# A change to a kernel

A Trainium2 kernel in raw Bass. Each change is traced through the code before it is run; then its result is given, and at the end why.

## The inputs

From the reference program:

~~~python
kernel_name = 'mk_macaron_d2_jaxref_r8_3252b5'
~~~

The reference program's inputs, by name, type and shape:

~~~text
L0_attn_x: float32 [16, 256, 128]
L0_attn_w_qkv: float32 [384, 128]
L0_attn_w_gated: float32 [128, 128]
L0_attn_w_proj: float32 [128, 128]
L0_attn_gn_weight: float32 [128]
L0_attn_gn_bias: float32 [128]
L0_ffn_rW1: float32 [128, 512]
L0_ffn_rb1: float32 [512]
L0_ffn_rW2: float32 [512, 512]
L0_ffn_rb2: float32 [512]
L0_ffn_rW3: float32 [512, 8]
L0_ffn_rb3: float32 [8]
L0_ffn_eW1: float32 [8, 128, 512]
L0_ffn_eb1: float32 [8, 512]
L0_ffn_eW2: float32 [8, 512, 128]
L0_ffn_eb2: float32 [8, 128]
L1_attn_w_qkv: float32 [384, 128]
L1_attn_w_proj: float32 [128, 128]
L1_attn_b_proj: float32 [128]
L1_ffn_wq: float32 [128, 128]
L1_ffn_wk: float32 [128, 128]
L1_ffn_wv: float32 [128, 128]
L1_ffn_wp: float32 [128, 128]
L1_ffn_wo: float32 [128, 128]
L1_ffn_ln1_g: float32 [128]
L1_ffn_ln1_b: float32 [128]
L1_ffn_ln2_g: float32 [128]
L1_ffn_ln2_b: float32 [128]
L1_ffn_sel_w: float32 [128, 32]
L1_ffn_keys: float32 [32, 128, 128]
L1_ffn_values: float32 [32, 128, 128]
~~~

## The kernel

This version passes the check below. Parts that the changes do not touch are left out, as marked.

~~~python
from contextlib import ExitStack
import numpy as np
import concourse.bass as bass
from concourse import mybir
F32 = mybir.dt.float32
F32R = mybir.dt.float32r
BF16 = mybir.dt.bfloat16
U32 = mybir.dt.uint32
ALU = mybir.AluOpType
ACT = mybir.ActivationFunctionType
AX = mybir.AxisListType
P = 128
B, T, C = 16, 256, 128
TT = T // P
H, HD = 16, 8
QUAD = 4
# ... lines 17 to 21 left out
ROWS = 96
# ... lines 23 to 27 left out
        self.psum, self.filled, self.emptied, self.per, self.banks = psum, filled, emptied, per, banks
    def nth(self, item, k):
        return item[0] * self.per + k + 1
    def bank(self, item, k):
        return self.psum[:, (item[1] * self.per + k) % self.banks, :]
# ... lines 33 to 42 left out
    def sb(self, name, shape, dt=F32):
        return self.ctx.enter_context(self.nc.sbuf_tensor(f"{self.tag}_{name}", shape, dt))
# ... lines 45 to 61 left out
def is_first(s, at=0):
    return isinstance(s, int) and s == at
def within(s, first, last):
    return not isinstance(s, int) or first <= s <= last
def before(item, n=1):
# ... lines 67 to 69 left out
def routed_ffn(nc, tag, x_sb, k, w):
    G, GT, NB = B // 2, 4, 2
    S = E0 * CAP
    SW, NW = 2 * CAP, E0 // 2
    W = GT * P
    x_g = x_sb[:, :, :].rearrange("p (g t) c -> p g t c", t=GT)
    with ExitStack() as ctx:
# ... lines 77 to 82 left out
        xt = a.sb("xt", [P, W])
# ... lines 84 to 277 left out
        def _(act):
# ... lines 279 to 288 left out
            def take_x(it):
                act.wait_ge(ra.filled, ra.nth(it, 0))
                nc.scalar.activation(xt_hi[:, :], ra.bank(it, 0), ACT.Copy)
                nc.scalar.activation(xt[:, :], ra.bank(it, 0), ACT.Copy).then_inc(ra.emptied, 1)
# ... lines 293 to 298 left out
            def step(it, inner=False):
# ... lines 300 to 306 left out
                if e:
                    act.wait_ge(ea.filled, ea.nth(e, 0))
                    nc.scalar.activation(xd[:, :, 0, :], ea.bank(e, 0)[:, 0:S].rearrange("p (e s) -> p e s", e=E0),
                                         ACT.Copy).then_inc(ea.emptied, 1)
# ... lines 311 to 330 left out
                if e:
                    act.wait_ge(ea.filled, ea.nth(e, 6))
                    nc.scalar.activation(eos[0:SW, 0, :, :].rearrange("p v c -> p (v c)"), ea.bank(e, 6)[0:SW, :],
                                         ACT.Copy).then_inc(ea.emptied, 1)
                    for t in (0, 2):
                        act.wait_ge(ea.filled, ea.nth(e, 7 + t // 2))
                        nc.scalar.activation(gts[0:SW, t, :, :].rearrange("p v c -> p (v c)"),
                                             ea.bank(e, 7 + t // 2)[0:SW, :], ACT.Copy).then_inc(ea.emptied, 1)
# ... lines 339 to 347 left out
            if w.load is not None:
                for hi, full in ((w.rw1_hi[:, :], w.rw1[:, :]), (w.rw2_hi[:, :, :], w.rw2[:, :, :])):
                    nc.scalar.activation(hi, full, ACT.Copy).then_inc(w.router_hi_ready, 1)
            steps(act, 0, G, step, lead=1, trail=2)
        @block.vector
        def _(dve):
# ... lines 354 to 364 left out
            def ln_apply(it):
                i = it[0]
                dve.wait_ge(ln_rstd, i + 1)
                for t in range(GT):
                    nc.vector.tensor_scalar(xn[:, it[1], t, :], x_g[:, i, t, :], mv[:, t, 0:1], rstd[:, t:t + 1],
                                            ALU.subtract, ALU.mult).then_inc(xn_ready, 1)
# ... lines 371 to 389 left out
            def softmax_divide(it):
# ... lines 391 to 398 left out
                nc.vector.tensor_tensor(sc[:, :, :], ex[:, :, :], den[:, :].unsqueeze(2).to_broadcast([P, GT, E0]),
                                        ALU.mult).then_inc(sc_ready, 1)
# ... lines 401 to 458 left out
            def residual(it):
                dve.wait_ge(ev.filled, ev.nth(it, 9))
                xs = x_g[:, it[0], :, :].rearrange("p t c -> p (t c)")
                nc.vector.scalar_tensor_tensor(xs, ev.bank(it, 9), 0.5, xs, ALU.mult, ALU.add)\
                    .then_inc(ev.emptied, 1)
            def step(it, inner=False):
# ... lines 465 to 467 left out
                if is_first(it[0]):
                    ln_measure(it)
                    ln_apply(it)
                    nc.vector.memset(eos[64:ROWS, :, :, :].rearrange("p b v c -> p (b v c)"), 0.0).then_inc(padded, 1)
                    nc.vector.memset(gts[64:ROWS, :, :, :].rearrange("p t v c -> p (t v c)"), 0.0).then_inc(padded, 1)
                    dve.wait_ge(w.router_loaded, w.router_count)
                    if w.load is not None:
                        for n, (lo, full, hi) in enumerate(((w.rw1_lo[:, :], w.rw1[:, :], w.rw1_hi[:, :]),
# ... lines 476 to 518 left out
                if is_first(it[0]):
# ... lines 520 to 525 left out
        def _(pool):
# ... lines 527 to 531 left out
            def weigh(it):
                pool.wait_ge(d_ready, it[0] + 1)
                nc.gpsimd.tensor_tensor(g[:, it[1], :, :], d[:, it[1], :, :],
                                        sc[:, :, :].rearrange("p t e -> p (t e)").unsqueeze(2)
                                        .to_broadcast([P, GT * E0, CAP]), ALU.mult).then_inc(g_ready, 1)
            def rest_of_x(it):
                pool.wait_ge(ra.emptied, ra.done(it, 0))
                nc.gpsimd.tensor_tensor(xt_lo[:, :], xt[:, :], xt_hi[:, :], ALU.subtract).then_inc(xt_ready, 1)
# ... lines 540 to 544 left out
            def step(it, inner=False):
                s = it[0]
                if is_first(s):
# ... lines 548 to 563 left out
        self.psum, self.filled, self.emptied, self.banks = psum, filled, emptied, banks
# ... lines 565 to 576 left out
    def bank(self, it, name):
        return self.psum[:, self._place(it, name)[1] % self.banks, :]
    def done(self, it, name):
        return self.nth(it, name) + self.banks
class Pipeline:
# ... lines 582 to 589 left out
    def attend(it):
        return before(it, 2) if within(it[0], 2, B + 1) else None
    @staticmethod
    def finish(it):
        return before(it, 3) if within(it[0], 3, B + 2) else None
    @staticmethod
    def run(eng, step):
        steps(eng, 0, Pipeline.LAST, step, lead=3, trail=3)
def heads_of(v):
    def at(vm, par, t):
        whole = vm[:, par, t, :, :]
        return bass.AP(whole.tensor, whole.offset, [list(whole.ap[0]), [C + HD, QUAD], [QUAD * HD, H // QUAD], [1, HD]])
    return at(*v)
STACKED = 16 * 2 * len(RUNS)
def slots_of(part, run, each, n):
    return bass.AP(part.tensor, part.offset, [[each, run], [H * n, HD], [1, H * n]])
def stack_parts(sp, parts, scratch, qs, ks, parts_ready, bounced, stacked, passed, sr):
    def step(it, inner=False):
        i, par = it
        if not is_first(i):
# ... lines 610 to 614 left out
        if not is_first(i) and not is_first(i, 1):
            sp.wait_ge(sr.filled, (i - 1) * H)
            sp.sem_inc(passed, 1)
        sp.wait_ge(bounced, i * 16 + 16)
        for first, run in RUNS:
            for dst, which, part, each in ((qs, 0, QSLOT[first], 0), (ks, 1, 0, 2 * P * T)):
                slots = slots_of(scratch[par, 2 * part + which], run, each, T)
                sp.dma_start(dst[first * HD:(first + run) * HD, par, :, :].rearrange("s h t -> s (h t)"), slots)\
                    .then_inc(stacked, 16)
    steps(sp, 0, B - 1, step, lead=2, trail=2)
    sp.wait_ge(stacked, B * STACKED)
def retention(nc, tag, x_sb, k, io):
    x_b = x_sb[:, :, :].rearrange("p (b t) c -> p b t c", t=TT)
    AB = 4
    LAG = 2
    with ExitStack() as ctx:
        a = Pool_(nc, ctx, tag)
        w0, wp = a.sb("w0", [P, 6, C]), a.sb("wp", [P, C])
        rope, decay, group = a.sb("rope", [P, 4, T]), a.sb("decay", [P, H, T + P]), a.sb("group", [P, P])
        gnw, gnb = a.sb("gnw", [P, 1]), a.sb("gnb", [P, 1])
        stats, mv = a.sb("stats", [P, TT, 6]), a.sb("mv", [P, TT, 2])
        veps, rstd = a.sb("veps", [P, TT]), a.sb("rstd", [P, TT])
        xn = a.sb("xn", [P, TT, C])
        xt = a.sb("xt", [P, T])
        qp, kp = a.sb("qp", [P, 2, T]), a.sb("kp", [P, 2, T])
        qk, rest = a.sb("qk", [P, 2, T]), a.sb("rest", [P, 2, T])
        parts = a.sb("parts", [P, 2, 3, 2, T], BF16)
        qs, ks = k.qs, k.ks
        scratch = nc.dram_tensor(f"{tag}_scratch", (2, 6, P, T), BF16, kind="Internal").ap()
        vm = a.sb("vm", [P, 2, TT, QUAD, C])
# ... lines 645 to 651 stand in the diff
        yn = a.sb("yn", [P, T])
        gated = a.sb("gated", [P, T])
# ... lines 654 to 660 stand in the diff
         y_veps, y_rstd, ga_ready, nb_ready, yn_ready, gated_ready, x_done, passed, decay_loaded) = [a.sem(n) for n in (
             "loaded", "vm_zero", "ln_stats", "ln_aggr", "ln_veps", "ln_rstd", "xn_ready", "qp_turned", "kp_turned",
             "qk_ready", "part1", "rest1", "part2", "parts_ready", "bounced", "stacked", "eg1", "eg2", "one_ready", "silu_ready",
             "av_done", "y_stats", "y_aggr", "dm_ready", "qv_ready", "y_veps", "y_rstd", "ga_ready", "nb_ready",
# ... lines 665 to 669 left out
        def _(sp):
            for dst, src in ((w0[:, :, :], io["w0"].rearrange("p (n c) -> p n c", c=C)), (rope[:, :, :], io["rope"]),
# ... lines 672 to 674 left out
            sp.dma_start(decay[:, :, :], io["decay"]).then_inc(decay_loaded, 16)
            stack_parts(sp, parts, scratch, qs, ks, parts_ready, bounced, stacked, passed, sr)
        @block.tensor
        def _(pe):
            def fill(it, name):
                pe.wait_ge(desk.emptied, desk.nth(it, name))
                return desk.bank(it, name)
            def attend_scores(it, n):
                h = (n % QUAD) * QUAD + n // QUAD
                pe.wait_ge(sr.emptied, sr.nth(it, n))
                out = sr.bank(it, n)
                nc.tensor.matmul(out[:, 0:T], ks[:, it[1], h, 0:P], qs[:, it[1], h, :], start=True, stop=True)
                nc.tensor.matmul(out[:, T:T + P], ks[:, it[1], h, P:T], qs[:, it[1], h, P:T], start=True,
                                 stop=True).then_inc(sr.filled, 1)
            def attend_values(it, n):
# ... lines 690 to 702 stand in the diff
                if n == 2 and prep:
                    out = fill(it, "v")
                    for t in range(TT):
# ... lines 706 to 719 stand in the diff
                        mm = nc.tensor.matmul(out[:, t * P:(t + 1) * P], gated[:, t * P:(t + 1) * P], wp[:, :],
                                              start=True, stop=True)
                    mm.then_inc(desk.filled, 1)
                if n == 11 and new:
                    pe.wait_ge(xn_ready, new[0] * TT + TT)
                    out = fill(it, "xt")
# ... lines 726 to 742 stand in the diff
                    pe.wait_ge(stacked, b[0] * STACKED + STACKED)
                    if not is_first(b[0]) and not is_first(b[0], 1):
                        pe.wait_ge(yn_ready, b[0] - 1)
                for n in range(H):
# ... lines 747 to 757 stand in the diff
        def _(act):
            act.sem_inc(desk.emptied, 2)
            def taken(it, name):
                act.wait_ge(desk.filled, desk.nth(it, name))
# ... lines 762 to 770 stand in the diff
                        act.wait_ge(vm_zero, 1)
                    for t in range(TT):
                        last = nc.scalar.activation(
# ... lines 774 to 779 stand in the diff
                if prep:
                    bank = taken(it, "g")
                    if not is_first(prep[0]):
                        act.wait_ge(silu_ready, prep[0])
                    nc.scalar.activation(gate[:, :], bank[:, 0:T], ACT.Copy)
                    nc.scalar.activation(eg[:, :], bank[:, 0:T], ACT.Exp, scale=-1.0).then_inc(desk.emptied, 1)
                if end:
                    bank = taken(it, "o")
                    if not is_first(end[0]):
                        act.wait_ge(x_done, end[0])
                    nc.scalar.activation(ob[:, :, :].rearrange("p t c -> p (t c)"), bank[:, 0:T], ACT.Copy)\
                        .then_inc(desk.emptied, 1)
                if new:
                    bank = taken(it, "xt")
                    nc.scalar.activation(xt[:, :], bank[:, 0:T], ACT.Copy).then_inc(desk.emptied, 1)
                    for name, dst in (("q", qp), ("k", kp)):
                        bank = taken(it, name)
                        if not is_first(new[0]):
                            act.wait_ge(qk_ready, new[0] * 2)
                        nc.scalar.activation(dst[:, :, :].rearrange("p u t -> p (u t)"), bank, ACT.Copy)\
                            .then_inc(desk.emptied, 1)
            Pipeline.run(act, step)
        @block.vector
        def _(dve):
            dve.sem_inc(sr.emptied, AB)
            nc.vector.memset(one[:, :], 1.0).then_inc(one_ready, 1)
            def turn(it, new, name):
                src, turned, u = (qp, qp_turned, 0) if name == "q" else (kp, kp_turned, 2)
                dve.wait_ge(desk.emptied, desk.done(it, name))
                nc.vector.tensor_tensor(src[:, :, :], src[:, :, :], rope[:, u:u + 2, :], ALU.mult).then_inc(turned, 1)
            def small(it, n):
# ... lines 811 to 828 stand in the diff
                        nc.vector.scalar_tensor_tensor(nb[:, :], mean[:, :], ga[:, 0:1], gnb[:, :], ALU.mult,
                                                       ALU.subtract).then_inc(nb_ready, 1)
                        dve.wait_ge(nb_ready, b + 1)
                        nc.vector.tensor_scalar(yn[:, :], y_ps[:, par, 0:T], ga[:, 0:1], nb[:, 0:1], ALU.mult,
# ... lines 833 to 835 left out
                        nc.vector.tensor_tensor(gated[:, :], yn[:, :], silu[:, par, :], ALU.mult)\
                            .then_inc(gated_ready, 1)
                if prep:
                    b, par = prep
                    if n == 1:
                        if not is_first(b) and not is_first(b, 1):
                            dve.wait_ge(bounced, b * 16 - 16)
                        dve.wait_ge(qk_ready, b * 2 + 2)
                        nc.vector.tensor_copy(parts[:, par, 0, :, :], qk[:, :, :]).then_inc(part1, 1)
                    if n == 3:
                        dve.wait_ge(rest1, b + 1)
                        nc.vector.tensor_copy(parts[:, par, 1, :, :], rest[:, :, :]).then_inc(part2, 1)
                    if n == 10:
                        dve.wait_ge(eg1, b + 1)
                        nc.vector.reciprocal(eg[:, :], eg[:, :]).then_inc(eg2, 1)
                if new:
                    b = new[0]
                    if n == 5:
                        for t in range(TT):
                            nc.vector.bn_stats(stats[:, t, :], x_b[:, b, t, :]).then_inc(ln_stats, 1)
                        dve.wait_ge(ln_stats, b * TT + TT)
                        nc.vector.memset(k.idle, 0.0)
# ... lines 858 to 864 stand in the diff
                                                    ALU.subtract, ALU.mult).then_inc(xn_ready, 1)
                        if is_first(b):
                            nc.vector.memset(vm[:, :, :, :, :].rearrange("p a b c d -> p (a b c d)"), 0.0)\
                                .then_inc(vm_zero, 1)
                            dve.wait_ge(loaded, LOADS)
                    if n == 14:
                        turn(it, new, "q")
                    if n == 15:
                        turn(it, new, "k")
# ... lines 874 to 889 stand in the diff
                    small(it, n)
            dve.wait_ge(k.loaded, k.loaded_count)
            Pipeline.run(dve, step)
        @block.gpsimd
        def _(pool):
            def step(it, inner=False):
                new, prep, end = Pipeline.start(it), Pipeline.prepare(it), Pipeline.finish(it)
                if prep:
                    b, par = prep
                    pool.wait_ge(part1, b + 1)
                    nc.gpsimd.tensor_tensor(rest[:, :, :], qk[:, :, :], parts[:, par, 0, :, :], ALU.subtract)\
# ... lines 901 to 904 left out
                if end:
                    b = end[0]
                    pool.wait_ge(desk.emptied, desk.done(it, "gv"))
# ... lines 908 to 911 left out
                if new:
                    b = new[0]
# ... lines 914 to 917 left out
                if prep:
                    b, par = prep
# ... lines 920 to 922 left out
                if end:
                    b = end[0]
                    pool.wait_ge(desk.emptied, desk.done(it, "o"))
                    nc.gpsimd.tensor_tensor(x_b[:, b, :, :], x_b[:, b, :, :], ob[:, :, :], ALU.add).then_inc(x_done, 1)
                if prep:
                    b, par = prep
                    pool.wait_ge(eg2, b + 1)
                    if not is_first(b) and not is_first(b, 1):
                        pool.wait_ge(gated_ready, b - 1)
                    nc.gpsimd.tensor_tensor(silu[:, par, :], gate[:, :], eg[:, :], ALU.mult).then_inc(silu_ready, 1)
                if new:
                    b = new[0]
                    for u, (src, turned) in enumerate(((qp, qp_turned), (kp, kp_turned))):
                        pool.wait_ge(turned, b + 1)
                        nc.gpsimd.tensor_tensor(qk[:, u, :], src[:, 0, :], src[:, 1, :], ALU.add).then_inc(qk_ready, 1)
            pool.wait_ge(k.loaded, k.loaded_count)
            pool.wait_ge(one_ready, 1)
            Pipeline.run(pool, step)
def head_at(hs):
    return (hs % QUAD) * QUAD + hs // QUAD
def positions_weights(nc, a, io, w):
    w.selw, w.ln = a.sb("selw", [P, E1]), a.sb("ln", [P, 4])
    w.ws = a.sb("ws", [ROWS, 2, H, C], BF16)
# ... lines 946 to 949 left out
    def load(sp):
# ... lines 951 to 957 left out
        for first, run in RUNS:
            for u in range(2):
                sp.dma_start(w.ws[first * HD:(first + run) * HD, u, :, :].rearrange("s h f -> s (h f)"),
# ... lines 961 to 992 left out
def softmax_attention(nc, tag, x_sb, k, io, w=None, x2t_all=None, gates=None):
    rel = w is not None
    x_b = x_sb[:, :, :].rearrange("p (b t) c -> p b t c", t=TT)
    SB = 2 if rel else 4
    NR, RRS, AHEAD, RAW = 16, 8, 5, 4
    TURN = 2 if rel else 3
    VALUES = TURN + 5
    with ExitStack() as ctx:
# ... lines 1001 to 1004 left out
        xn, xt = a.sb("xn", [P, TT, C]), a.sb("xt", [P, T])
        qk, rest = a.sb("qk", [P, 2, T]), a.sb("rest", [P, 2, T])
        parts = a.sb("parts", [P, 2, 3, 2, T], BF16)
        qs, ks = k.qs, k.ks
        scratch = nc.dram_tensor(f"{tag}_scratch", (2, 6, P, T), BF16, kind="Internal").ap()
        vm = a.sb("vm", [P, 2, TT, QUAD, C])
        nm = a.sb("nm", [P, SB, 2])
        zs = a.sb("zs", [P, 2, TT, H])
        pr = a.sb("pr", [P, 4, 2, T])
        pts = a.sb("pts", [P, 2, TT, QUAD, T])
        rz, rz8, rzb = a.sb("rz", [P, TT, H]), a.sb("rz8", [P, TT, H, HD]), a.sb("rzb", [P, T])
        yn, ob = a.sb("yn", [P, T]), a.sb("ob", [P, TT, C])
        if rel:
# ... lines 1018 to 1027 left out
            x2s = xt
# ... lines 1029 to 1033 left out
        sr = Ring(a.ps("sr", [P, SB, 512]), a.sem("sr_filled"), a.sem("sr_emptied"), NR, SB)
        tr = [Ring(a.ps(f"tr{e}", [P, 1, 512]), a.sem(f"tr{e}_filled"), a.sem(f"tr{e}_emptied"), NR // 2, 1)
              for e in range(2)]
        y_ps = a.ps("y", [P, 512])
        desk = Desk(a.ps("desk", [P, 1, 512]), a.sem("desk_filled"), a.sem("desk_emptied"),
                    [("rz", 3), ("v", 1), ("o", 3)] + ([("x2t", 3), ("sel", 3)] if rel else []) +
                    [("xt", 0), ("qk", 0)], 1)
        if rel:
            ur = Ring(a.ps("ur", [P, 2, 512]), a.sem("ur_filled"), a.sem("ur_emptied"), H, 2)
        names = ("loaded wq_scaled vm_zero ln_stats ln_aggr ln_veps ln_rstd xn_ready part1 rest1 part2 parts_ready "
                 "bounced stacked passed nm_ready av_done rz_ready rz8_ready yn_ready bias_added x_done").split()
        (loaded, wq_scaled, vm_zero, ln_stats, ln_aggr, ln_veps, ln_rstd, xn_ready, part1, rest1, part2, parts_ready,
         bounced, stacked, passed, nm_ready, av_done, rz_ready, rz8_ready, yn_ready, bias_added, x_done) = [
# ... lines 1047 to 1053 left out
        attend, finish, prep, new = Pipeline.attend, Pipeline.finish, Pipeline.prepare, Pipeline.start
        def turning(it, n):
            if n >= TURN:
                return (attend(it), n - TURN)
            return (finish(it), NR - TURN + n)
        def relating(it, n, ahead=AHEAD):
            if n + ahead < NR:
# ... lines 1061 to 1067 stand in the diff
        @block.sync
        def _(sp):
            sp.dma_start(wq[:, :, :], io["w4" if rel else "w5"].rearrange("p (n c) -> p n c", c=C)).then_inc(loaded, 16)
            sp.dma_start(wo[:, :], io["w4p" if rel else "w5p"]).then_inc(loaded, 16)
            if rel:
# ... lines 1073 to 1079 left out
            stack_parts(sp, parts, scratch, qs, ks, parts_ready, bounced, stacked, passed, sr)
        @block.tensor
        def _(pe):
            def fill(it, name):
                pe.wait_ge(desk.emptied, desk.nth(it, name))
                return desk.bank(it, name)
            def relate(b, hs):
# ... lines 1087 to 1091 left out
                for u in range(2):
                    mm = nc.tensor.matmul(out[:, u * T:(u + 1) * T], w.ws[:, u, h, :], qs[:, b[1], h, :],
                                          start=True, stop=True)
                mm.then_inc(ur.filled, 1)
            def scores(b, n):
                r, jj, t = n // QUAD, n // 2 % 2, n % 2
                pe.wait_ge(sr.emptied, sr.nth(b, n))
                if rel and t == 0:
                    pe.wait_ge(rr_lo_ready, b[0] * H + n + 2)
                for x in range(2):
                    h = (2 * jj + x) * QUAD + r
                    out = sr.bank(b, n)[:, x * T:(x + 1) * T]
                    mm = nc.tensor.matmul(out, qs[:, b[1], h, t * P:(t + 1) * P], ks[:, b[1], h, :],
                                          start=True, stop=not rel)
                    if rel:
                        at = (slice(None), (n - t + x) % RRS, slice(t * P, (t + 1) * P))
# ... lines 1108 to 1110 left out
                mm.then_inc(sr.filled, 1)
            def turn_round(b, n):
                ring = tr[n % 2]
                pe.wait_ge(ring.emptied, ring.nth(b, n // 2))
                pe.wait_ge(sr.emptied, sr.done(b, n))
# ... lines 1116 to 1121 left out
            def values(b, r):
# ... lines 1123 to 1126 left out
                for st in range(TT):
                    for j in range(QUAD):
                        q = slice(j * QUAD * HD, (j + 1) * QUAD * HD)
                        mm = nc.tensor.matmul(y_ps[q, 0:T], vm[:, b[1], st, r, q], pts[:, r % 2, st, j, :],
                                              start=(r == 0 and st == 0), stop=(r == QUAD - 1 and st == TT - 1),
                                              skip_group_check=True)
                mm.then_inc(av_done, 1)
            def small(it, n):
                b, e = new(it), finish(it)
                if n == 3 and e:
                    pe.wait_ge(rz8_ready, e[0] + 1)
                    out = fill(it, "rz")
# ... lines 1139 to 1142 left out
                if n == VALUES - 3 and prep(it):
                    out = fill(it, "v")
                    for t in range(TT):
                        mm = nc.tensor.matmul(out[:, t * P:(t + 1) * P], xt[:, t * P:(t + 1) * P], wq[:, 2, :],
                                              start=True, stop=True)
                    mm.then_inc(desk.filled, 1)
                if n == VALUES - 1 and e:
                    out = fill(it, "o")
# ... lines 1151 to 1155 left out
                if rel and n == 10 and e:
                    out = fill(it, "x2t")
# ... lines 1158 to 1161 left out
                if rel and n == 12 and e:
                    out = fill(it, "sel")
# ... lines 1164 to 1167 left out
                if n == 13 and b:
                    pe.wait_ge(xn_ready, b[0] * TT + TT)
                    out = fill(it, "xt")
# ... lines 1171 to 1173 left out
                if n == 15 and b:
                    if is_first(b[0]):
                        pe.wait_ge(loaded, LOADS)
                        pe.wait_ge(wq_scaled, 1)
                    out = fill(it, "qk")
                    for u in range(2):
                        mm = nc.tensor.matmul(out[:, u * T:(u + 1) * T], wq[:, u, :], xt[:, :], start=True, stop=True)
                    mm.then_inc(desk.filled, 1)
            def step(it, inner=False):
                if attend(it) and is_first(attend(it)[0]):
# ... lines 1184 to 1186 left out
                for n in range(NR):
# ... lines 1188 to 1192 left out
                    if attend(it):
                        if n == 0 and not rel:
                            pe.wait_ge(stacked, attend(it)[0] * STACKED + STACKED)
                        scores(attend(it), n)
# ... lines 1197 to 1199 left out
                    for r in range(QUAD):
                        at = VALUES + r * QUAD
                        if n == at and attend(it):
                            values(attend(it), r)
                        if n == at - NR and finish(it):
                            values(finish(it), r)
            pe.wait_ge(k.loaded, k.loaded_count)
            Pipeline.run(pe, step)
        def take_turned(eng, b, n, copy):
# ... lines 1209 to 1211 left out
            if n % QUAD < 2 and (r >= 2 or later_than(b, 1)):
                eng.wait_ge(av_done, b[0] * QUAD + r - 1)
# ... lines 1214 to 1216 left out
        def _(act):
            act.sem_inc(desk.emptied, 1)
            act.sem_inc(tr[1].emptied, 1)
            act.sem_inc(sr.emptied, SB)
            def copy(dst, src_):
                return nc.scalar.activation(dst, src_, ACT.Copy)
            def taken(it, name):
                act.wait_ge(desk.filled, desk.nth(it, name))
                return desk.bank(it, name)
            def exponentials(b, n):
# ... lines 1227 to 1232 left out
                for x in range(2):
                    h = head_at(hs + x)
                    last = nc.scalar.activation(pr[:, n % 4, x, :], sr.bank(b, n)[:, x * T:(x + 1) * T], ACT.Exp,
                                                bias=nm[:, n % SB, x:x + 1], accum_out=zs[:, b[1], t, h:h + 1])
                last.then_inc(sr.emptied, 1)
            def small(it, n):
# ... lines 1239 to 1242 left out
                if n == VALUES - 3 and p:
# ... lines 1244 to 1246 left out
                    if not is_first(p[0]) and not is_first(p[0], 1):
                        act.wait_ge(av_done, (p[0] - 1) * QUAD)
# ... lines 1249 to 1277 left out
                if n == 15 and b:
# ... lines 1279 to 1281 left out
                    copy(qk[:, :, :].rearrange("p u t -> p (u t)"), bank).then_inc(desk.emptied, 1)
            def round_terms(b, hs):
                act.wait_ge(rr_ready, b[0] * H + hs + 1)
                if hs % 2 == 0 and (hs >= RRS or later_than(b, 1)):
                    act.wait_ge(sr.filled, b[0] * NR + hs + 2 - RRS)
                nc.scalar.activation(rr_hi[:, hs % RRS, :], rr[:, hs % RAW, :], ACT.Copy).then_inc(rr_hi_ready, 1)
# ... lines 1288 to 1303 left out
        def _(dve):
# ... lines 1305 to 1315 left out
            def normalise(dst, value, mv_, rstd_, ready):
                for t in range(TT):
                    nc.vector.tensor_scalar(dst(t), value(t), mv_[:, t, 0:1], rstd_[:, t:t + 1], ALU.subtract,
                                            ALU.mult).then_inc(ready, 1)
            def once():
# ... lines 1321 to 1323 left out
                nc.vector.memset(vm[:, :, :, :, :].rearrange("p a b c d -> p (a b c d)"), 0.0).then_inc(vm_zero, 1)
# ... lines 1325 to 1328 left out
            def maxima(b, n):
                dve.wait_ge(sr.filled, sr.nth(b, n))
                nc.vector.tensor_reduce(nm[:, n % SB, :], sr.bank(b, n).rearrange("p (x s) -> p x s", x=2), AX.X,
                                        ALU.max, negate=True).then_inc(nm_ready, 1)
            def rotate(b, hs):
                dve.wait_ge(ur.filled, ur.nth(b, hs))
                if hs >= 2 or later_than(b, 1):
                    dve.wait_ge(rr_ready, b[0] * H + hs - 1)
                nc.vector.tensor_tensor(tmp[:, hs % 2, :, :], ur.bank(b, hs).rearrange("p (u t) -> p u t", u=2),
                                        turn[:, :, :], ALU.mult).then_inc(ur.emptied, 1)
# ... lines 1339 to 1376 left out
            def small(it, n):
                b, p, e = new(it), prep(it), finish(it)
                if e:
                    i, par = e
                    if n == 1:
                        dve.wait_ge(sr.emptied, sr.done(e, NR - 1))
# ... lines 1383 to 1386 left out
                    if n == VALUES - 3:
                        dve.wait_ge(av_done, (i + 1) * QUAD)
                        dve.wait_ge(desk.emptied, desk.done(it, "rz"))
                        nc.vector.tensor_tensor(yn[:, :], y_ps[:, 0:T], rzb[:, :], ALU.mult).then_inc(yn_ready, 1)
# ... lines 1391 to 1403 left out
                if p:
                    i, par = p
                    if n == 1:
                        if not is_first(i) and not is_first(i, 1):
                            dve.wait_ge(bounced, i * 16 - 16)
                        dve.wait_ge(desk.emptied, desk.done(before(it), "qk"))
                        nc.vector.tensor_copy(parts[:, par, 0, :, :], qk[:, :, :]).then_inc(part1, 1)
# ... lines 1411 to 1445 left out
        def _(pool):
# ... lines 1447 to 1451 left out
            def add_forms(b, hs):
                if hs >= RAW or later_than(b, 1):
                    pool.wait_ge(rr_lo_ready, b[0] * H + hs + 1 - RAW)
# ... lines 1455 to 1457 left out
            def rest_of_terms(b, hs):
                pool.wait_ge(rr_hi_ready, b[0] * H + hs + 1)
                nc.gpsimd.tensor_tensor(rr_lo[:, hs % RRS, :], rr[:, hs % RAW, :], rr_hi[:, hs % RRS, :], ALU.subtract)\
                    .then_inc(rr_lo_ready, 1)
            def small(it, n):
                b, p, e = new(it), prep(it), finish(it)
                if p:
                    i, par = p
                    if n == 1:
                        pool.wait_ge(part1, i + 1)
                        nc.gpsimd.tensor_tensor(rest[:, :, :], qk[:, :, :], parts[:, par, 0, :, :], ALU.subtract)\
# ... lines 1469 to 1501 left out
            Pipeline.run(pool, step)
def mixture(nc, tag, x_sb, k, w, x2t, gates):
    G, GT = 8, 4
    HB, OB = 4, 4
    LAG = 2
    CHUNK = 8
    with ExitStack() as ctx:
# ... lines 1509 to 1523 left out
        def _(pe):
            def hidden(it, e):
                g, par = it
                if is_first(g) and e % CHUNK == 0:
# ... lines 1528 to 1543 left out
            def step(it, inner=False):
                for e in range(E1 + LAG):
                    if e < E1:
                        hidden(it, e)
                    if e >= LAG:
                        output(it, e - LAG)
            steps(pe, 0, G - 1, step)
        @block.scalar
        def _(act):
            act.sem_inc(hr.emptied, HB)
            def split_x(it):
                nc.scalar.activation(x_hi[:, it[1], :], x2_g[:, it[0], :], ACT.Copy).then_inc(x_hi_ready, 1)
# ... lines 1556 to 1563 left out
            for c in range(0, E1, CHUNK):
                nc.scalar.activation(keys_hi[:, c:c + CHUNK, :], w.keys[:, c:c + CHUNK, :], ACT.Copy)\
# ... lines 1566 to 1568 left out
        def _(dve):
            dve.sem_inc(our.emptied, OB)
            def step(it, inner=False):
# ... lines 1572 to 1574 left out
                for e in range(E1):
                    dve.wait_ge(our.filled, our.nth(it, e))
                    for t in range(GT):
                        out = our.bank(it, e)[:, t * P:(t + 1) * P]
                        if e == 0:
                            last = nc.vector.tensor_scalar(acc[:, t, :], out, gg[:, t, e:e + 1], None, ALU.mult)
                        else:
                            if t == 0:
                                dve.wait_ge(our.emptied, our.done(it, e - 1))
                            last = nc.vector.scalar_tensor_tensor(acc[:, t, :], out, gg[:, t, e:e + 1], acc[:, t, :],
                                                                  ALU.mult, ALU.add)
                    last.then_inc(our.emptied, 1)
                dve.wait_ge(our.emptied, our.done(it, E1 - 1))
                nc.vector.scalar_tensor_tensor(x_g[:, g, :, :], acc[:, :, :], 0.5, x_g[:, g, :, :], ALU.mult, ALU.add)
            dve.wait_ge(w.experts_loaded, w.experts_count)
            for n, c in enumerate(range(0, E1, CHUNK)):
# ... lines 1591 to 1604 left out
def constants(nc, a, cst):
# ... lines 1606 to 1618 left out
    k.qs, k.ks = a.sb("qs", [ROWS, 2, H, T], BF16), a.sb("ks", [ROWS, 2, H, T], BF16)
    return k
def load_x(nc, k, x, x_sb, ws):
    with ExitStack() as ctx:
        a = Pool_(nc, ctx, "load")
        x_in, table_in, zeroed = a.sem("x_in"), a.sem("table_in"), a.sem("zeroed")
# ... lines 1625 to 1630 left out
        @block.vector
        def _(dve):
            nc.vector.memset(k.ones_bf, 1.0).then_inc(k.loaded, 1)
            nc.vector.memset(k.eps, EPS).then_inc(k.loaded, 1)
            nc.vector.memset(k.minus_half, -0.5).then_inc(k.loaded, 1)
# ... lines 1636 to 1651 stand in the diff
        stored = a.sem("stored")
        block = ctx.enter_context(nc.Block())
        @block.sync
        def _(sp):
            sp.dma_start(out.rearrange("b (t p) c -> p (b t) c", p=P), x_sb[:, :, :]).then_inc(stored, 16)
# ... lines 1657 to 1684 left out
def program(nc, io, stages=(1, 2, 3, 4, 5, 6)):
    with ExitStack() as ctx:
# ... lines 1687 to 1691 left out
        load_x(nc, k, io["x"], x_sb, w.ws)
# ... lines 1693 to 1711 left out
def shape_tables():
# ... lines 1713 to 1721 left out
    rope = np.repeat(rope.transpose(2, 0, 1), H, 0)
    gamma = 1.0 - 2.0 ** (-5.0 - np.arange(H))
    diff = np.arange(T)[None, :] - np.arange(P)[:, None]
    decay = np.where(diff[:, None, :] >= 0, gamma[None, :, None] ** np.maximum(diff, 0)[:, None, :], 0.0)
    decay = np.concatenate([decay, decay[:, :, 0:P]], 2) * HD ** -0.5
    group = np.kron(np.eye(H), np.full((HD, HD), 1.0 / HD))
# ... lines 1728 to 1732 left out
    return {"cst": f(cst), "rope": f(rope), "decay": f(decay), "group": f(group), "pe": f(pe), "turn": f(turn)}
def layouts(v):
    v = {n: np.asarray(a) for n, a in v.items()}
    swap = np.arange(C) ^ 1
    dh = np.arange(C).reshape(H, HD).T.reshape(-1)
# ... lines 1738 to 1740 left out
    out = {
# ... lines 1742 to 1748 left out
        "w0": np.concatenate([qkv0[0][dh].T, qkv0[0][swap][dh].T, qkv0[1][dh].T, qkv0[1][swap][dh].T, v["L0_attn_w_gated"].T,
# ... lines 1750 to 1771 left out
~~~

## The check

Each version is built for the chip and then run in the instruction-level simulator with its race detector on. The run must end, and the outputs must be finite and agree with the reference within bounds. A version can fail by a data race, a semaphore race, a deadlock, NaN or inf, wrong values, a read of memory that it has not written, or a refusal by the build. The simulator fills memory that was never written with NaN and refuses most reads of bytes that still belong to an earlier tile.

## Change 1, to the kernel above

~~~diff
--- before.py
+++ after.py
@@ -645,7 +645,7 @@
         one = a.sb("one", [P, 1])
         gate, eg = a.sb("gate", [P, T]), a.sb("eg", [P, T])
         silu = a.sb("silu", [P, 2, T])
-        att = a.sb("att", [P, AB, T + P])
+        att = a.sb("att", [P, 8, T + P])
         ystats, ymv = a.sb("ystats", [P, 6]), a.sb("ymv", [P, 2])
         mean, dmean, qv, var = [a.sb(n, [P, 1]) for n in ("mean", "dmean", "qv", "var")]
         veps_y, rstd_y, ga, nb = [a.sb(n, [P, 1]) for n in ("veps_y", "rstd_y", "ga", "nb")]
@@ -654,7 +654,7 @@
         ob = a.sb("ob", [P, TT, C])
         y_ps = a.ps("y", [P, 2, 512])
         desk = Desk(a.ps("desk", [P, 2, 512]), a.sem("desk_filled"), a.sem("desk_emptied"),
-                    [("gm", 3), ("v", 1), ("gv", 3), ("g", 1), ("o", 3), ("xt", 0), ("q", 0), ("k", 0)], 2)
+                    [("v", 1), ("gm", 3), ("gv", 3), ("g", 1), ("xt", 0), ("o", 3), ("q", 0), ("k", 0)], 2)
         sr = Ring(a.ps("sr", [P, AB, 512]), a.sem("sr_filled"), a.sem("sr_emptied"), H, AB)
         (loaded, vm_zero, ln_stats, ln_aggr, ln_veps, ln_rstd, xn_ready, qp_turned, kp_turned, qk_ready, part1, rest1,
          part2, parts_ready, bounced, stacked, eg1, eg2, one_ready, silu_ready, av_done, y_stats, y_aggr, dm_ready, qv_ready,
@@ -690,13 +690,13 @@
                 r, j = n // QUAD, n % QUAD
                 q = slice(j * QUAD * HD, (j + 1) * QUAD * HD)
                 pe.wait_ge(sr.emptied, sr.done(it, n))
-                nc.tensor.matmul(y_ps[q, it[1], 0:T], vm[:, it[1], 0, r, q], att[:, n % AB, 0:T],
+                nc.tensor.matmul(y_ps[q, it[1], 0:T], vm[:, it[1], 0, r, q], att[:, n % 8, 0:T],
                                  start=(r == 0), stop=False, skip_group_check=True)
-                nc.tensor.matmul(y_ps[q, it[1], P:T], vm[:, it[1], 1, r, q], att[:, n % AB, T:T + P],
+                nc.tensor.matmul(y_ps[q, it[1], P:T], vm[:, it[1], 1, r, q], att[:, n % 8, T:T + P],
                                  start=False, stop=(r == QUAD - 1), skip_group_check=True).then_inc(av_done, 1)
             def small(it, n):
                 new, prep, end = Pipeline.start(it), Pipeline.prepare(it), Pipeline.finish(it)
-                if n == 1 and end:
+                if n == 3 and end:
                     pe.wait_ge(y_aggr, end[0] + 1)
                     nc.tensor.matmul(fill(it, "gm")[:, 0:1], group[:, :], ymv[:, 0:1], start=True, stop=True)\
                         .then_inc(desk.filled, 1)
@@ -706,14 +706,14 @@
                         mm = nc.tensor.matmul(out[:, t * P:(t + 1) * P], xt[:, t * P:(t + 1) * P], w0[:, 5, :],
                                               start=True, stop=True)
                     mm.then_inc(desk.filled, 1)
-                if n == 4 and end:
+                if n == 6 and end:
                     pe.wait_ge(qv_ready, end[0] + 1)
                     nc.tensor.matmul(fill(it, "gv")[:, 0:1], group[:, :], qv[:, :], start=True, stop=True)\
                         .then_inc(desk.filled, 1)
-                if n == 6 and prep:
+                if n == 7 and prep:
                     nc.tensor.matmul(fill(it, "g")[:, 0:T], w0[:, 4, :], xt[:, :], start=True, stop=True)\
                         .then_inc(desk.filled, 1)
-                if n == 9 and end:
+                if n == 12 and end:
                     out = fill(it, "o")
                     pe.wait_ge(gated_ready, end[0] + 1)
                     for t in range(TT):
@@ -726,17 +726,17 @@
                     for t in range(TT):
                         mm = nc.tensor.transpose(out[:, t * P:(t + 1) * P], xn[:, t, :], k.ident)
                     mm.then_inc(desk.filled, 1)
-                if n in (13, 14) and new:
+                if n in (14, 15) and new:
                     if is_first(new[0]):
                         pe.wait_ge(loaded, LOADS)
                     pe.wait_ge(desk.emptied, desk.done(it, "xt"))
-                    out = fill(it, "qk"[n - 13])
+                    out = fill(it, "qk"[n - 14])
                     for u in range(2):
-                        mm = nc.tensor.matmul(out[:, u * T:(u + 1) * T], w0[:, 2 * (n - 13) + u, :], xt[:, :],
+                        mm = nc.tensor.matmul(out[:, u * T:(u + 1) * T], w0[:, 2 * (n - 14) + u, :], xt[:, :],
                                               start=True, stop=True)
                     mm.then_inc(desk.filled, 1)
             def step(it, inner=False):
-                b = Pipeline.attend(it)
+                b, end = Pipeline.attend(it), Pipeline.finish(it)
                 if b:
                     if is_first(b[0]):
                         pe.wait_ge(vm_zero, 1)
@@ -747,11 +747,10 @@
                     small(it, n)
                     if b:
                         attend_scores(b, n)
-                        if n >= LAG:
-                            attend_values(b, n - LAG)
-                if b:
-                    for n in range(H - LAG, H):
-                        attend_values(b, n)
+                    if n >= LAG and b:
+                        attend_values(b, n - LAG)
+                    if n < LAG and end:
+                        attend_values(end, H + n - LAG)
             pe.wait_ge(k.loaded, k.loaded_count)
             Pipeline.run(pe, step)
         @block.scalar
@@ -762,9 +761,6 @@
                 return desk.bank(it, name)
             def step(it, inner=False):
                 new, prep, end = Pipeline.start(it), Pipeline.prepare(it), Pipeline.finish(it)
-                if end:
-                    bank = taken(it, "gm")
-                    nc.scalar.activation(mean[:, :], bank[:, 0:1], ACT.Copy).then_inc(desk.emptied, 1)
                 if prep:
                     bank = taken(it, "v")
                     if is_first(prep[0]):
@@ -774,6 +770,9 @@
                             heads_of((vm, prep[1], t)),
                             bank[:, t * P:(t + 1) * P].rearrange("p (j r d) -> p r j d", r=QUAD, d=HD), ACT.Copy)
                     last.then_inc(desk.emptied, 1)
+                if end:
+                    bank = taken(it, "gm")
+                    nc.scalar.activation(mean[:, :], bank[:, 0:1], ACT.Copy).then_inc(desk.emptied, 1)
                 if end:
                     bank = taken(it, "gv")
                     nc.scalar.activation(var[:, :], bank[:, 0:1], ACT.Copy).then_inc(desk.emptied, 1)
@@ -811,18 +810,19 @@
                 new, prep, end = Pipeline.start(it), Pipeline.prepare(it), Pipeline.finish(it)
                 if end:
                     b, par = end
-                    if n == 0:
+                    if n == 2:
+                        dve.wait_ge(av_done, b * H + H)
                         nc.vector.bn_stats(ystats[:, :], y_ps[:, par, 0:T]).then_inc(y_stats, 1)
                         dve.wait_ge(y_stats, b + 1)
                         nc.vector.memset(k.idle, 0.0)
                         nc.vector.bn_aggr(ymv[:, :], ystats[:, :]).then_inc(y_aggr, 1)
-                    if n == 2:
+                    if n == 4:
                         dve.wait_ge(desk.emptied, desk.done(it, "gm"))
                         nc.vector.tensor_tensor(dmean[:, :], ymv[:, 0:1], mean[:, :], ALU.subtract).then_inc(dm_ready, 1)
                         dve.wait_ge(dm_ready, b + 1)
                         nc.vector.scalar_tensor_tensor(qv[:, :], dmean[:, :], dmean[:, 0:1], ymv[:, 1:2], ALU.mult,
                                                        ALU.add).then_inc(qv_ready, 1)
-                    if n == 7:
+                    if n == 9:
                         dve.wait_ge(y_rstd, b + 1)
                         nc.vector.tensor_tensor(ga[:, :], rstd_y[:, :], gnw[:, :], ALU.mult).then_inc(ga_ready, 1)
                         dve.wait_ge(ga_ready, b + 1)
@@ -858,7 +858,7 @@
                         for t in range(TT):
                             last = nc.vector.bn_aggr(mv[:, t, :], stats[:, t, :])
                         last.then_inc(ln_aggr, 1)
-                    if n == 8:
+                    if n == 7:
                         dve.wait_ge(ln_rstd, b + 1)
                         for t in range(TT):
                             nc.vector.tensor_scalar(xn[:, t, :], x_b[:, b, t, :], mv[:, t, 0:1], rstd[:, t:t + 1],
@@ -874,16 +874,14 @@
             def decayed(b, n):
                 h = (n % QUAD) * QUAD + n // QUAD
                 dve.wait_ge(sr.filled, sr.nth(b, n))
-                if not (is_first(b[0]) and n < AB):
-                    dve.wait_ge(av_done, b[0] * H + n - AB + 1)
-                nc.vector.tensor_tensor(att[:, n % AB, :], sr.bank(b, n)[:, 0:T + P], decay[:, h, :], ALU.mult)\
+                if not (is_first(b[0]) and n < 8):
+                    dve.wait_ge(av_done, b[0] * H + n - 8 + 1)
+                nc.vector.tensor_tensor(att[:, n % 8, :], sr.bank(b, n)[:, 0:T + P], decay[:, h, :], ALU.mult)\
                     .then_inc(sr.emptied, 1)
             def step(it, inner=False):
                 b, end = Pipeline.attend(it), Pipeline.finish(it)
                 if b and is_first(b[0]):
                     dve.wait_ge(decay_loaded, 16)
-                if end:
-                    dve.wait_ge(av_done, end[0] * H + H)
                 for n in range(H):
                     if b:
                         decayed(b, n)
@@ -1061,7 +1059,7 @@
                 return (attend(it), n + ahead)
             return (prep(it), n + ahead - NR)
         def acts(n):
-            return rel or n % 2 == 1
+            return rel or (n % 2 == 1 and n % 4 != 3)
         def later_than(b, first):
             return not isinstance(b[0], int) or b[0] >= first
         LOADS = 16 * (4 if rel else 3)
@@ -1636,16 +1634,13 @@
             dve.wait_ge(table_in, 16)
             nc.vector.tensor_copy(k.tri_bf, k.table[:, P:2 * P]).then_inc(k.loaded, 1)
             dve.sem_inc(k.loaded, 1)
-            for rows in (slice(32, 64), slice(64, ROWS)):
-                nc.vector.memset(k.qs[rows, :, :, :].rearrange("p a h t -> p (a h t)"), 0.0)
+            for tile, rows in ((k.qs, slice(32, 64)), (k.qs, slice(64, ROWS)), (k.ks, slice(32, 64))):
+                nc.vector.memset(tile[rows, :, :, :].rearrange("p a h t -> p (a h t)"), 0.0)
         @block.gpsimd
         def _(pool):
-            for n, tile in enumerate((ws, k.ks)):
-                for m, rows in enumerate((slice(32, 64), slice(64, ROWS))):
-                    if n or m:
-                        pool.wait_ge(zeroed, 2 * n + m)
-                    nc.gpsimd.memset(tile[rows, :, :, :].rearrange("p a h t -> p (a h t)"), 0.0).then_inc(zeroed, 1)
-            pool.wait_ge(zeroed, 4)
+            for n, (tile, rows) in enumerate(((ws, slice(32, 64)), (ws, slice(64, ROWS)), (k.ks, slice(64, ROWS)))):
+                nc.gpsimd.memset(tile[rows, :, :, :].rearrange("p a h t -> p (a h t)"), 0.0).then_inc(zeroed, 1)
+                pool.wait_ge(zeroed, n + 1)
 def store_x(nc, x_sb, out):
     with ExitStack() as ctx:
         a = Pool_(nc, ctx, "store")
~~~

### Trace

1. The diff, in order.
   - `att` grows from `AB` = 4 to 8 slots of 384 fp32, 6144 more bytes per partition.
   - The `desk` list becomes v, gm, gv, g, xt, o, q, k on the same two banks.
   - `attend_values` indexes `att[:, n % 8]`.
   - TensorE `small` moves gm to n = 3, gv to 6, g to 7, o to 12, and q and k to 14 and 15; v stays at 2 and xt at 11.
   - The last two `attend_values` move into the next step's n = 0 and 1.
   - ScalarE takes "v" before "gm".
   - VectorE moves its finish work to n = 2, 4 and 9, moves the `av_done` wait inside n = 2, and moves xn to n = 7.
   - `decayed` uses 8 slots.
   - `acts(n)` drops n % 4 == 3 when `rel` is false.
   - `load_x` moves the zeroing of `ks` rows 32 to 63 to VectorE.

2. `att` slots. Can slot n % 8 be overwritten while TensorE still reads it? `decayed(b, n)` waits for `av_done` of b*16 + n - 7. For b = 0, n = 8 that is 1, so value 0 has left slot 0. For b = 1, n = 0 it is 9, so value 8 has left slot 0. For b = 1, n = 6 it is 15, and value 14 of item 0 used slot 6. For b = 15, n = 15 it is 248, the completion of value 7. The slots are guarded.

3. The deferred values. In step s, `end` is item s-3, and TensorE does its values 14 and 15 at n = 0 and 1. They read `vm` at parity (s-3) % 2, which is also that of `prep` = s-1. Can ScalarE overwrite that `vm` too soon? Its copy follows `taken(it, "v")`, and TensorE fills "v" at n = 2, after both values. The Trainium skill's TensorE page states that matmuls start and complete in program order, so the fill's increment follows those reads. Closed.

4. `y_ps`. VectorE's `bn_stats` at n = 2 now follows `dve.wait_ge(av_done, b * H + H)`, 16 for item 0, which TensorE reaches at n = 1. From n = 2 TensorE writes the other parity's bank. Before it reuses a bank, `pe.wait_ge(yn_ready, b[0] - 1)` covers the item two before. No collision is found here.

5. Does the new timing deadlock before "o"? At n = 3 TensorE waits for `y_aggr`, made by VectorE at n = 2, which needs scores 2 and values up to 15 of the ending item. Both are issued earlier. VectorE at n = 4 needs gm emptied by ScalarE, which first takes v, filled at n = 2. TensorE at n = 6 needs `qv_ready` from n = 4. xt at n = 11 needs xn from n = 7. "o" at n = 12 needs `gated_ready`, fed from VectorE's n = 9 chain; part of that chain is left out. Nothing printed forms a cycle.

6. Desk order against TensorE order. TensorE fills v(2), gm(3), gv(6), g(7), xt(11), o(12), q(14), k(15). This is exactly the new list. In a full step, relative places are v 0, gm 1, gv 2, g 3, xt 4, o 5, q 6, k 7. `bank` takes the place modulo 2, so xt and q share a bank, and o and k share the other.

7. Desk order against ScalarE order. After g, the unchanged ScalarE lines run `if end: bank = taken(it, "o")` and its copy with `.then_inc(desk.emptied, 1)`. Only then comes `if new: bank = taken(it, "xt")` with the copy into `xt`. So is the consumption order still the desk order? The diff moved only the gm block, after v. ScalarE takes o, then xt, while the list says xt, then o.

8. Follow the counts in step 3, the first with `new` = 3, `prep` = 2 and `end` = 0. Let E be `desk.emptied` after g is emptied, counting the initial `act.sem_inc(desk.emptied, 2)`. `done` is `nth` plus two banks, so done("xt") is E + 1 and done("o") is E + 2. The wait for fill "q" is nth("q"), which is the emptying of place 4, also E + 1.
   - TensorE fills xt at n = 11 and o at n = 12.
   - ScalarE passes `taken(it, "o")` once both fills have arrived. It copies o, and `emptied` becomes E + 1.
   - TensorE at n = 14 evaluates `pe.wait_ge(desk.emptied, desk.done(it, "xt"))` and the wait in `fill(it, "q")`. Both are met at E + 1, although xt has not been copied.

9. Does another line hold TensorE back until the xt copy? Before the q matmuls at n = 14 come only the `is_first` wait on `loaded` and the score and value waits. `sr.emptied` comes from VectorE, whose finish work depends on gated, not on `xt`. `attend_values` waits on `sr.emptied` too. None depends on ScalarE's xt copy.

10. So two conflicts stand. The q matmul reads `xt[:, :]` as its moving operand while `nc.scalar.activation(xt[:, :], bank[:, 0:T], ACT.Copy)` writes it. The q matmul also writes the very PSUM bank that this activation reads. The PSUM page of the Trainium skill treats a TensorE write against a ScalarE read of one bank and quadrant as a collision that hardware does not arbitrate. The ordering is missing on every schedule of such a step.

11. Other counts. Pool's wait done("o") is E + 2, reached only after both copies, so `ob` is safe. VectorE's `turn` waits on q and k counts, which ScalarE produces in order after xt. These uses close.

12. `acts`. With `rel` false, odd turns with n % 4 == 3 move off ScalarE, so `tr[1].emptied` gains a second incrementing engine. The ring has one bank: TensorE waits for each emptying before the next fill, so the increments alternate in order. Part of the handler's body is left out.

13. `load_x`. VectorE zeroes `qs` rows 32 to 95 and `ks` rows 32 to 63; Pool zeroes `ws` rows 32 to 95 and `ks` rows 64 to 95. The regions are disjoint, and 32 rows from partition 32 stay in one quadrant. Pool's waits 1, 2, 3 match its three increments. Closed.

14. Weighing. The slot growth, deferred values, loading and turn split all close. The swapped xt and o in the desk list, with ScalarE still taking o first, lets o's increment stand for xt. From step 3 on, the q matmul is unordered with the xt copy in both SBUF and PSUM. Finite wrong values could follow, but the race detector should meet the unordered accesses first. The forecast is a data race.

Verdict before the run: it fails with a data race (chance of passing: 4 in 100).

### Result

The version failed with a data race.

~~~text
RaceCondition: Single-core race (core 0)
READ(r2_xt) without proper synchronization with prior op WRITE(r2_xt) which is Activation instruction #291, but this READ is only synchronized with Activation instructions through #290.
Prior Instruction I-3398 : ACT Activation wait:S[r2_desk_filled]>=18 out=[dt.float32@r2_xt_set:[[256, 128], [1, 256]]] in=[dt.float32@r2_desk_set+512:[[1024, 128], [1, 256]], 0, 1, 0] func=ActivationFunctionType.Copy  update:S[r2_desk_emptied]++1
Current Instruction I-2683 :  PE Matmult wait:S[r2_desk_emptied]>=20 out=[dt.float32@r2_desk_set+512:[[1024, 128], [1, 256]]] in=[dt.float32@r2_xt_set:[[256, 128], [1, 256]], dt.float32@r2_w0_set:[[768, 128], [1, 128]]] start_tensor_calc=True stop_tensor_calc=True tile_size=(128, 128) tile_position=(0, 0) 
~~~

## Trying a fix

Steps 7 and 8 found it. `r2_xt` copy I-3398 takes the 18th desk fill; q matmul I-2683 waits for `r2_desk_emptied` 20, which the 19th fill's copy, o, can supply first. The repair makes ScalarE take xt before o, the list's and TensorE's order.

~~~diff
--- before.py
+++ after.py
@@ -783,4 +783,7 @@
                     nc.scalar.activation(gate[:, :], bank[:, 0:T], ACT.Copy)
                     nc.scalar.activation(eg[:, :], bank[:, 0:T], ACT.Exp, scale=-1.0).then_inc(desk.emptied, 1)
+                if new:
+                    bank = taken(it, "xt")
+                    nc.scalar.activation(xt[:, :], bank[:, 0:T], ACT.Copy).then_inc(desk.emptied, 1)
                 if end:
                     bank = taken(it, "o")
@@ -790,6 +793,4 @@
                         .then_inc(desk.emptied, 1)
                 if new:
-                    bank = taken(it, "xt")
-                    nc.scalar.activation(xt[:, :], bank[:, 0:T], ACT.Copy).then_inc(desk.emptied, 1)
                     for name, dst in (("q", qp), ("k", kp)):
                         bank = taken(it, name)
~~~

Count 20 now means that xt has been copied, so both the `xt` read and the reuse of its PSUM bank are ordered; count 21 still covers o. The xt fill at n = 11 does not depend on the o copy, so no cycle appears, and no space or increment is added. The remaining risk is a fault in a later stage, such as the moved turns of `acts`, that the first race hid. Chance of passing: 84 in 100.

The patched version passed the check.

The run confirms that the reordered ScalarE lines remove the race and that no second fault was behind it; the patched version was not run on a chip. The patch cures the fault and keeps every hunk of the change, though no run tested any of those hunks alone. With it, the o copy follows the xt copy on ScalarE. Swapping the two in the `desk` list and in TensorE's fills would be the other place to mend.

## Why change 1 failed

An emptied count names a place in the `desk` list, so the list, TensorE's fills and ScalarE's copies have to run in one order, unless the waits still show each needed copy done. The rule comes from `nth` and `done`, which turn a place into a count. Before the change all three ran o, then xt, and that agreement protected the q matmul.

A chip could be harmed too (not run): no wait in the printed code holds q back until the xt copy is done, and the PSUM page says such a collision is not arbitrated.

The trace in hindsight. The forecast was right, with the right cause. Steps 6 to 8 decide it. Two side remarks in step 9 are false. It says VectorE's "finish work depends on gated", but VectorE writes `gated`, from `yn` and `silu`. It also says that "only" the `loaded`, score and value waits come before the q matmuls, but between the xt fill and q TensorE also passes the waits of the o fill at n = 12, on `desk.emptied` and on `gated_ready`. No printed line makes either of these wait for the xt copy, so the conclusion stands.

The second conflict, on the PSUM bank in step 10, fits the offset 512 that both printed instructions name, and the patched version does not have it. Steps 5 and 12 leaned on left-out lines. The patched version keeps the `acts` and `load_x` changes of steps 12 and 13 and passed with them, which agrees with both steps but tests neither alone.

To carry over. When slots of a counted ring such as `desk` are reordered, compare the list with the filling order and the consuming order on each engine, because an emptied count names a place in the list and not the buffer that was copied.
